# A change to a kernel

A Trainium2 kernel in Tile for eight cores. Each change is traced through the code before it is run; then its result is given, and at the end why.

## The inputs

From the reference program:

~~~python
kernel_name = 'mk_adaln_d1_jaxref_r8_1c12f7'
~~~

The reference program's inputs, by name, type and shape, before any split over the cores:

~~~text
L0_attn_hidden_states: bfloat16 [4, 512, 256]
L0_attn_Wq: bfloat16 [2048, 256]
L0_attn_bq: bfloat16 [2048]
L0_attn_Wk: bfloat16 [2048, 256]
L0_attn_bk: bfloat16 [2048]
L0_attn_Wv: bfloat16 [2048, 256]
L0_attn_bv: bfloat16 [2048]
L0_attn_Wo: bfloat16 [256, 2048]
L0_attn_bo: bfloat16 [256]
L0_ffn_W_fc: bfloat16 [1024, 256]
L0_ffn_W_proj: bfloat16 [256, 1024]
L0_c: bfloat16 [4, 256]
L0_wmod: bfloat16 [256, 1536]
~~~

## The kernel

This version passes the check below.

~~~python
import numpy as np
import ml_dtypes
from concourse import mybir
import concourse.bass as bass
from concourse.libnrt import (
    PhysicalAddress,
    get_dma_mask_from_physical,
    logical_to_physical_core_id,
)
from concourse.masks import make_identity
F = mybir.dt.float32
B = mybir.dt.bfloat16
A = mybir.AluOpType
AF = mybir.ActivationFunctionType
X = mybir.AxisListType.X
POOL = mybir.EngineType.Pool
PSUM = bass.MemoryType.PSUM
SC = 128.0 ** -0.5
CHUNKS = [(0, 1), (2, 3)]
ACT = mybir.EngineType.Activation
DVE = mybir.EngineType.DVE
PE = mybir.EngineType.PE
def input_shard_spec():
    all8 = ("core_a", "core_b", "hbm")
    bat = ("core_a", "core_b")
    return {
        "L0_attn_hidden_states": (bat, None, None),
        "L0_c": (bat, None),
        "L0_attn_Wq": ("hbm", None),
        "L0_attn_Wk": ("hbm", None),
        "L0_attn_Wv": ("hbm", None),
        "L0_attn_bq": ("hbm",),
        "L0_attn_bk": ("hbm",),
        "L0_attn_bv": ("hbm",),
        "L0_attn_Wo": (None, "hbm"),
        "L0_ffn_W_fc": (all8, None),
        "L0_ffn_W_proj": (None, all8),
    }
ORDER = """
TW11:T EXP:S TW00:T XN3:V F5:T XN1:V STB:G ETW11:V MOD:T ETW00:S XN2:V TW01:T XN0:V BIAS:T M1:V ETW01:S TA0:V HT0:T F3:T EH0:S HT1:T BQ:V F3:T EH1:V
TW10:T TB0:V TW20:T ETW10:S PJ01:T ETW20:S TA1:V TC0:G PJ11:T RAW010:S TB1:V RAW011:S TW30:T TC1:V TW21:T RAW110:S RT010:G RT011:V PJ10:T RAW111:S
ETW21:V ETW30:V GT:T RAW101:S RT110:V RAW100:S TT:T RT111:G GA:V TW31:T ETT:S PJ20:T ETW31:V GN:S RT101:V WV1:T RAW200:S GB:V RT100:G WO1:T RAW201:S
RO11:V PJ31:T EWV1:S GC:V RT201:V PJ30:T RAW310:S AG:G RO10:V RAW311:S GBO:G WV0:T RT200:V RAW301:S PJ00:T BB0:G RT311:V RAW300:S EWV0:V BB1:G PJ21:T
RAW001:S RT300:V RT301:G RAW000:S RT310:V WO0:T RAW211:S RT000:V VP1:T RAW210:S EWO0:V RT001:G VP0:T RT211:V EVP1:S RO00:V EVP0:S VP2:T RO20:V W20:V
RO31:G VP3:T RO30:V EVP2:S W21:V EVP3:S S_4:T RO01:V RT210:G F2:T EWO1:V S_0:T M_4:V BE:T X_4:S M_0:V F1:T RO21:V S_10:T X_0:S EBE:V F10:T R_4:V
M_10:V N_4:G S_1:T R_0:V X_10:S N_0:V T_0:T M_1:V S_2:T ET_0:S R_10:V N_10:V X_1:S C_0_0:T M_2:V T_4:T T_10:T EC_0_0:S R_1:V ET_4:V S_9:T X_2:S N_1:V
C_4_0:T M_9:V T_1:T F8:T ET_1:V X_9:S EC_4_0:V S_5:T R_2:V ET_10:V N_2:G C_1_0:T M_5:V S_6:T EC_1_0:S R_9:V C_10_0:T X_5:S M_6:V N_9:G T_2:T EC_10_0:V
X_6:S S_3:T ET_2:V R_5:V C_2_2:T M_3:V N_5:G S_7:T EC_2_2:V X_3:S T_9:T R_6:V M_7:V C_2_0:T N_6:G T_5:T EC_2_0:S S_8:T ET_9:S ET_5:V O01:T R_3:V M_8:V
X_7:S N_3:V O00:T X_8:S X00:V R_7:V N_7:V C_5_0:T ES0:V T_3:T SQ:S EC_5_0:V SW0:G T_7:T R_8:V ET_3:V C_9_0:T N_8:V T_6:T EC_9_0:S ET_7:V C_3_0:T X10:V
T_8:T ET_6:V EC_3_0:S LN0:V C_7_0:T F4:T ET_8:V EC_7_0:S LR0:G C_6_0:T X20:V F3:T EC_6_0:S HP00:T HP01:T C_8_0:T H200:V H201:S UP01:T EC_8_0:S UP00:T
RL01:S O10:T RL00:V HQ01:V HQ00:V O11:T ES1:S SW1:G FO0:T X01:V X11:V GP0:T LN1:V MS0:V LR1:S MR0:G LRI1:V X21:V FIN0:V HP11:T HP10:T H211:S H210:V
SEND0:G UP11:T UP10:T RL11:S F2:T RL10:S HQ11:V UP13:T HQ10:G UP12:T RL13:V F7:T RL12:S HQ13:V HQ12:V GP1:T FO1:T MS1:V MR1:S MRI1:V FIN1:V SEND1:G
"""
def _tables():
    d = np.arange(0, 128, 2, dtype=np.float32)
    inv = (1.0 / (np.float32(10000.0) ** (d / np.float32(128)))).astype(np.float32)
    fr = inv[:, None] * np.arange(512, dtype=np.float32)[None, :]
    cs = np.stack([np.cos(fr), np.sin(fr)], 1)
    cs = np.concatenate([cs, cs], 0).astype(ml_dtypes.bfloat16)
    sel = np.zeros((2, 128, 2), np.float32)
    sel[0, :, 0] = 1.0
    sel[1, :, 1] = 1.0
    return cs, sel
def kernel(tc, ins, outs):
    nc = tc.nc
    V, S, G, T = nc.vector, nc.scalar, nc.gpsimd, nc.tensor
    cs_np, sel_np = _tables()
    cs_d = nc.inline_tensor(cs_np, name="rope_tab")
    sel_d = nc.inline_tensor(sel_np, name="half_sel")
    x_d = ins["L0_attn_hidden_states"]
    Wq, Wk, Wv, Wo = (ins["L0_attn_W" + n] for n in "qkvo")
    bq, bk, bv, bo = (ins["L0_attn_b" + n] for n in "qkvo")
    Wfc, Wpj = ins["L0_ffn_W_fc"], ins["L0_ffn_W_proj"]
    c_d, wm_d = ins["L0_c"], ins["L0_wmod"]
    with (
        tc.tile_pool(name="const", bufs=1) as cp,
        tc.tile_pool(name="work", bufs=2) as wp,
        tc.tile_pool(name="pss", bufs=2, space=PSUM) as pS,
        tc.tile_pool(name="psp", bufs=2, space=PSUM) as pP,
        tc.tile_pool(name="psc", bufs=1, space=PSUM) as pC,
    ):
        x_sb = cp.tile([128, 4, 256], B, name="x_sb")
        x_r = x_d[0].rearrange("(c p) i -> p c i", p=128)
        cT = cp.tile([128, 2], B, name="cT")
        rows = cp.tile([24, 128], B, name="rows")
        wm = cp.tile([128, 2, 1536], B, name="wm")
        wm_r = wm_d[:, :].rearrange("(k p) j -> p k j", p=128)
        wqk = [cp.tile([128, 8, 256], B, name=n) for n in ("wq", "wk")]
        wv = cp.tile([128, 8, 256], B, name="wv")
        wo = cp.tile([128, 2, 1024], B, name="wo")
        wq_r = Wq[:, :].rearrange("(h d) i -> d h i", d=128)
        wk_r = Wk[:, :].rearrange("(h d) i -> d h i", d=128)
        wv_r = Wv[:, :].rearrange("(h d) i -> d h i", d=128)
        cs = cp.tile([128, 2, 512], B, name="cs")
        wfc = cp.tile([128, 256], B, name="wfc")
        wpj = cp.tile([128, 2, 128], B, name="wpj")
        bo_b = cp.tile([128, 256], B, name="bo_b")
        hbT = T.partition_id() % 2
        hbG = G.partition_id() % 2
        jnk = cp.tile([1, 2], F, name="jnk")
        wz = cp.tile([128, 128], B, name="wz")
        V.memset(jnk[:], 1.0)
        V.memset(wz[:], 0.0)
        S.activation(jnk[:, 0:1], jnk[:, 1:2], AF.Exp)
        nc.sync.dma_start(out=x_sb[:, 0:2], in_=x_r[:, 0:2])
        nc.scalar.dma_start(out=cT[:], in_=c_d[0].rearrange("(k p) -> p k", p=128), allow_slow_non_contiguous=True)
        nc.sync.dma_start(out=x_sb[:, 2:4], in_=x_r[:, 2:4])
        nc.scalar.dma_start(out=wqk[1][:, 0:4], in_=wk_r[:, 0:4])
        nc.sync.dma_start(out=wqk[0][:, 0:4], in_=wq_r[:, 0:4])
        nc.sync.dma_start(out=wm[:, :, 0:512], in_=wm_r[:, :, 0:512])
        nc.sync.dma_start(out=wfc[:], in_=Wfc[:, :])
        nc.sync.dma_start(out=wpj[:], in_=Wpj[:, :].rearrange("(k p) h -> p k h", p=128))
        nc.sync.dma_start(out=cs[:], in_=cs_d[:])
        nc.sync.dma_start(out=wqk[0][:, 4:8], in_=wq_r[:, 4:8])
        nc.sync.dma_start(out=wqk[1][:, 4:8], in_=wk_r[:, 4:8])
        nc.sync.dma_start(out=wv[:], in_=wv_r)
        nc.sync.dma_start(out=wm[:, :, 512:1536], in_=wm_r[:, :, 512:1536])
        nc.sync.dma_start(out=bo_b[:], in_=bo[:].rearrange("(o j) -> o j", o=1).to_broadcast([128, 256]))
        nc.sync.dma_start(out=wo[:], in_=Wo[:, :].rearrange("(k p) o -> p k o", p=128))
        every = cp.tile([128, 8, 512], B, name="every")
        recv = cp.tile([128, 2, 256], B, name="recv")
        fin = cp.tile([128, 2, 8, 256], B, name="fin")
        with (
            tc.manual_schedule(engines={PE, ACT, DVE, POOL}),
            tc.collective(replica_groups=[list(range(8))], shared_outs=[every[:], recv[:], fin[:]], sems=5) as cc,
        ):
            s_w, s_x, s_f = cc.sems[0], cc.sems[1:3], cc.sems[3:5]
            D = {}
            def task(name, *a):
                def deco(f):
                    D[name] = lambda e: f(e, *a)
                    return f
                return deco
            def copy(e, out, in_):
                {"V": V.tensor_copy, "S": S.copy, "G": G.tensor_copy}[e](out, in_)
            def affine(e, out, in_, scale, bias):
                if e == "S":
                    S.activation(out, in_, AF.Identity, bias=bias, scale=scale)
                else:
                    V.tensor_scalar(out, in_, scale, bias, A.mult, A.add)
            def tt(e, *a):
                (V if e == "V" else G).tensor_tensor(*a)
            hf = cp.tile([128, 4], F, name="hf")
            idt = cp.tile([128, 128], B, name="idt")
            msk = cp.tile([128, 128], B, name="msk")
            one1 = cp.tile([1, 128], B, name="one1")
            make_identity(nc, idt[:])
            for r0, bb in ((0, bq), (8, bk), (16, bv)):
                nc.gpsimd.dma_start(out=rows[r0 : r0 + 8, :], in_=bb[:].rearrange("(h d) -> h d", d=128))
            G.memset(hf[:], -0.5)
            G.memset(msk[:], 0.0)
            G.affine_select(out=msk[:], in_=msk[:], pattern=[[-1, 128]], compare_op=A.is_ge, fill=-1.0e9, base=0, channel_multiplier=1)
            G.memset(fin[:, :, 1:8].bitcast(F), 0.0)
            V.memset(one1[:], 1.0)
            def warm(n):
                wz_ps = pC.tile([128, 256], F, name="wz_ps", tag="op")
                for _ in range(n):
                    T.matmul(wz_ps[:, 0:128], wz[:], wz[:], start=True, stop=True)
            ce = cp.tile([128, 2], F, name="ce")
            sT = cp.tile([128, 2], B, name="sT")
            sTb = cp.tile([128, 2, 128], B, name="sTb")
            st = cp.tile([128, 4, 6], F, name="st")
            mv = cp.tile([128, 4, 2], F, name="mv")
            rs = cp.tile([128, 4], F, name="rs")
            nb = cp.tile([128, 4], F, name="nb")
            eps = cp.tile([128, 2], F, name="eps")
            V.memset(eps[:, 0:1], 1e-5)
            V.memset(eps[:, 1:2], 1.1920928955078125e-07)
            xn = cp.tile([128, 4, 256], B, name="xn")
            warm(36)
            S.activation(ce[:], cT[:], AF.Exp, scale=-1.0)
            for c in range(4):
                V.bn_stats(st[:, c], x_sb[:, c])
            for c in range(4):
                V.bn_aggr(mv[:, c], st[:, c])
            S.activation(rs[:], mv[:, :, 1], AF.Sqrt, bias=eps[:, 0:1])
            V.tensor_scalar(ce[:], ce[:], 1.0, None, A.add)
            V.reciprocal(ce[:], ce[:])
            V.tensor_tensor(sT[:], ce[:], cT[:], A.mult)
            V.reciprocal(rs[:], rs[:])
            V.scalar_tensor_tensor(nb[:], mv[:, :, 0], -1.0, rs[:], A.mult, A.mult)
            def xnorm(e, c):
                affine(e, xn[:, c], x_sb[:, c], rs[:, c : c + 1], nb[:, c : c + 1])
            for c in range(4):
                task(f"XN{c}", c)(xnorm)
            @task("EXP")
            def _(e):
                S.activation(jnk[:, 0:1], jnk[:, 1:2], AF.Exp)
            @task("SQ")
            def _(e):
                S.activation(jnk[:, 0:1], jnk[:, 1:2], AF.Sqrt)
            wT = cp.tile([128, 4, 2, 2, 2, 2, 64], B, name="wT")
            wvT = cp.tile([128, 2, 1024], B, name="wvT")
            woT = cp.tile([128, 8, 256], B, name="woT")
            t = {}
            def tw(e, p, wi):
                tp = t["tw", p, wi] = pP.tile([128, 2, 2, 2, 64], B, name="tp", tag="ptp")
                for k in range(2):
                    for h in range(2):
                        T.transpose(tp[:, k, h].rearrange("p a b -> p (a b)"), wqk[wi][:, 2 * p + h, 128 * k : 128 * k + 128], idt[:])
            def e_tw(e, p, wi):
                for k in range(2):
                    copy(e, wT[:, p, wi, k].rearrange("p two h d -> p h two d"), t["tw", p, wi][:, k])
            def wvt(e, half):
                tp = t["wv", half] = pP.tile([128, 2, 4, 128], B, name="tp", tag="ptp")
                for k in range(2):
                    for h in range(4):
                        T.transpose(tp[:, k, h], wv[:, 4 * half + h, 128 * k : 128 * k + 128], idt[:])
            def e_wvt(e, half):
                copy(e, wvT[:, :, 512 * half : 512 * half + 512], t["wv", half][:].rearrange("p k h d -> p k (h d)"))
            qk = cp.tile([128, 4, 2, 2, 512], B, name="qk")
            v_sb = cp.tile([128, 4, 1024], B, name="v_sb")
            hT = cp.tile([128, 2, 512], B, name="hT")
            m1 = cp.tile([128, 4], F, name="m1")
            bqk = cp.tile([128, 2, 8], F, name="bqk")
            bqs = cp.tile([128, 2, 8], F, name="bqs")
            bvb = cp.tile([128, 8], B, name="bvb")
            def pj(e, p, two):
                if ("raw", p) not in t:
                    for n in ("raw", "t1", "t2"):
                        t[n, p] = wp.tile([128, 2, 2, 512], B, name=n, tag=n, bufs=4)
                ps = t["pj", p, two] = pS.tile([128, 2, 512], F, name="pj", tag="sp")
                for wi in range(2):
                    for k in range(2):
                        T.matmul(ps[:, wi], wT[:, p, wi, k, two].rearrange("p h d -> p (h d)"), hT[:, k], start=(k == 0), stop=(k == 1))
            def raw(e, p, two, wi):
                out, in_ = t["raw", p][:, two, wi], t["pj", p, two][:, wi]
                if wi == 0:
                    affine(e, out, in_, SC, bqs[:, two, p : p + 1])
                elif e == "S":
                    S.activation(out, in_, AF.Identity, bias=bqk[:, two, 4 + p : 5 + p])
                else:
                    V.tensor_scalar(out, in_, bqk[:, two, 4 + p : 5 + p], None, A.add)
            def rt(e, p, two, n):
                tt(e, t[("t1", "t2")[n], p][:, two], t["raw", p][:, two], cs[:, n : n + 1].to_broadcast([128, 2, 512]), A.mult)
            def ro(e, p, two):
                tt(e, qk[:, p, two], t["t1", p][:, two], t["t2", p][:, 1 - two], A.add if two else A.subtract)
            def vp(e, c):
                ps = t["vp", c] = pS.tile([128, 2, 512], F, name="pv", tag="sp")
                for half in range(2):
                    for k in range(2):
                        T.matmul(ps[:, half], hT[:, k, 128 * c : 128 * c + 128], wvT[:, k, 512 * half : 512 * half + 512], start=(k == 0), stop=(k == 1))
            def e_vp(e, c):
                copy(e, v_sb[:, c], t["vp", c][:].rearrange("p a b -> p (a b)"))
            for p in range(4):
                for wi in range(2):
                    task(f"TW{p}{wi}", p, wi)(tw)
                    task(f"ETW{p}{wi}", p, wi)(e_tw)
                    for two in range(2):
                        task(f"RAW{p}{two}{wi}", p, two, wi)(raw)
                        task(f"RT{p}{two}{wi}", p, two, wi)(rt)
                for two in range(2):
                    task(f"PJ{p}{two}", p, two)(pj)
                    task(f"RO{p}{two}", p, two)(ro)
                task(f"VP{p}", p)(vp)
                task(f"EVP{p}", p)(e_vp)
            for half in range(2):
                task(f"WV{half}", half)(wvt)
                task(f"EWV{half}", half)(e_wvt)
            @task("BIAS")
            def _(e):
                m_ps = t["m"] = pC.tile([128, 256], F, name="m_ps", tag="cx")
                for two in range(2):
                    for hh in range(2):
                        T.matmul(m_ps[64 * hh : 64 * hh + 64, 16 + 8 * two : 24 + 8 * two], rows[:, 64 * two : 64 * two + 64], idt[0:24, hh:16:2], start=True, stop=True)
                T.matmul(m_ps[:, 32:40], rows[:], idt[0:24, 16:24], start=True, stop=True)
            @task("MOD")
            def _(e):
                m_ps = t["mod"] = pC.tile([128, 256], F, name="mod", tag="op")
                for j in range(4):
                    for k in range(2):
                        T.matmul(m_ps[:, j : j + 1], wm[:, k, 128 * j : 128 * j + 128], sT[:, k : k + 1], start=(k == 0), stop=(k == 1))
            def ht(e, k):
                t["h", k] = pP.tile([128, 512], B, name="h_ps", tag="ptp")
                for c in range(4):
                    T.transpose(t["h", k][:, 128 * c : 128 * c + 128], xn[:, c, 128 * k : 128 * k + 128], idt[:])
            @task("M1")
            def _(e):
                V.tensor_copy(m1[:, 0:2], t["mod"][:, 0:2])
                V.tensor_scalar(m1[:, 2:4], t["mod"][:, 2:4], 1.0, None, A.add)
            for k in range(2):
                task(f"HT{k}", k)(ht)
                @task(f"EH{k}", k)
                def _(e, k):
                    affine(e, hT[:, k], t["h", k][:], m1[:, 2 + k : 3 + k], m1[:, k : k + 1])
            @task("BQ")
            def _(e):
                mb = t["m"][:, 16:32].rearrange("p (a b) -> p a b", a=2)
                V.tensor_copy(bqk[:], mb)
                V.tensor_scalar(bqs[:], mb, SC, None, A.mult)
                V.tensor_copy(bvb[:], t["m"][:, 32:40])
            @task("STB")
            def _(e):
                copy(e, sTb[:], sT[:, :, None].to_broadcast([128, 2, 128]))
            tern = cp.tile([128, 2, 256], B, name="tern")
            mine = cp.tile([128, 512], B, name="mine")
            src = (wfc[:], wpj[:].rearrange("p k h -> p (k h)"))
            g4 = lambda a: a.rearrange("p (g e) -> p g e", g=4)
            def tern_a(e, n):
                s4 = wp.tile([128, 4], F, name="s4", tag="s4")
                sb = t["sb", n] = wp.tile([128, 4], B, name="sb4", tag="sb4")
                th = t["th", n] = wp.tile([128, 2, 4], F, name="th", tag="th")
                V.tensor_reduce(s4[:], g4(src[n]), X, A.add, apply_absolute_value=True)
                V.tensor_scalar(sb[:], s4[:], 1.0 / 64.0, 1e-8, A.mult, A.max)
                V.tensor_scalar(th[:, 0], sb[:], 0.501953125, None, A.mult)
                V.tensor_scalar(th[:, 1], sb[:], -0.501953125, None, A.mult)
            def tern_b(e, n):
                pos = t["pos", n] = wp.tile([128, 256], B, name="pos", tag="pos")
                neg = t["neg", n] = wp.tile([128, 256], B, name="neg", tag="neg")
                th = t["th", n]
                V.tensor_tensor(g4(pos[:]), g4(src[n]), th[:, 0, :, None].to_broadcast([128, 4, 64]), A.is_gt)
                V.tensor_tensor(g4(neg[:]), g4(src[n]), th[:, 1, :, None].to_broadcast([128, 4, 64]), A.is_lt)
            def tern_c(e, n):
                pos, neg, sb = t["pos", n], t["neg", n], t["sb", n]
                tt(e, pos[:], pos[:], neg[:], A.subtract)
                tt(e, g4(tern[:, n]), g4(pos[:]), sb[:, :, None].to_broadcast([128, 4, 64]), A.mult)
            for n in range(2):
                task(f"TA{n}", n)(tern_a)
                task(f"TB{n}", n)(tern_b)
                task(f"TC{n}", n)(tern_c)
            @task("TT")
            def _(e):
                t["tt"] = pP.tile([128, 4, 128], B, name="tt_ps", tag="ptp")
                for n in range(2):
                    for k in range(2):
                        T.transpose(t["tt"][:, 2 * n + k], tern[:, n, 128 * k : 128 * k + 128], idt[:])
            @task("ETT")
            def _(e):
                copy(e, mine[:], t["tt"][:].rearrange("p a b -> p (a b)"))
            @task("AG")
            def _(e):
                inc = cc.remote_dma_broadcast_einops(every[:], mine[:], remote_sem=s_w, repeat="R p f -> S p R f")
                cc.wait_inc(s_w, inc, acquire=[every[:]])
            gg = cp.tile([128, 2, 256], B, name="gg")
            m2 = cp.tile([128, 4], F, name="m2")
            gr = cp.tile([128, 512], F, name="gr")
            g2 = cp.tile([128, 512], F, name="g2")
            gm = cp.tile([128, 512], F, name="gm")
            be = cp.tile([1, 256], B, name="be")
            @task("GT")
            def _(e):
                g_ps = t["g"] = pS.tile([128, 2, 512], F, name="g_ps", tag="sp")
                for gi, j0 in ((0, 512), (1, 1280)):
                    for k in range(2):
                        T.matmul(g_ps[:, 0, 256 * gi : 256 * gi + 256], sTb[:, k], wm[:, k, j0 : j0 + 256], start=(k == 0), stop=(k == 1))
                for j in range(4):
                    for k in range(2):
                        T.matmul(g_ps[:, 1, j : j + 1], wm[:, k, 768 + 128 * j : 768 + 128 * j + 128], sT[:, k : k + 1], start=(k == 0), stop=(k == 1))
            @task("GN")
            def _(e):
                S.activation(gr[:], t["g"][:, 0], AF.Copy, scale=-1.0)
            @task("GA")
            def _(e):
                V.tensor_copy(m2[:, 0:2], t["g"][:, 1, 0:2])
                V.tensor_scalar(m2[:, 2:4], t["g"][:, 1, 2:4], 1.0, None, A.add)
                V.tensor_scalar(g2[:], t["g"][:, 0], 0.0, 2.0, A.is_ge, A.mult)
            @task("GB")
            def _(e):
                V.scalar_tensor_tensor(gm[:], t["g"][:, 0], 0.25, gr[:], A.max, A.max)
            @task("GC")
            def _(e):
                V.scalar_tensor_tensor(gg[:].rearrange("p a b -> p (a b)"), g2[:], 1.0, gm[:], A.subtract, A.mult)
            def wot(e, hh):
                tp = t["wo", hh] = pP.tile([128, 4, 256], B, name="tp", tag="ptp")
                for h in range(4):
                    for k in range(2):
                        T.transpose(tp[:, h, 128 * k : 128 * k + 128], wo[:, k, 128 * (4 * hh + h) : 128 * (4 * hh + h) + 128], idt[:])
            def e_wot(e, hh):
                V.tensor_tensor(woT[:, 4 * hh : 4 * hh + 4], t["wo", hh][:], gg[:, 0:1].to_broadcast([128, 4, 256]), A.mult)
            for hh in range(2):
                task(f"WO{hh}", hh)(wot)
                task(f"EWO{hh}", hh)(e_wot)
            @task("BE")
            def _(e):
                t["be"] = pC.tile([128, 256], F, name="be_ps", tag="cx")
                for h in range(8):
                    T.matmul(t["be"][0:1, 0:256], bvb[:, h : h + 1], woT[:, h], start=(h == 0), stop=(h == 7))
            @task("EBE")
            def _(e):
                copy(e, be[:], t["be"][0:1, 0:256])
            bases = [cp.tile([128, 256], F, name=f"base{ci}") for ci in range(2)]
            gbo = cp.tile([128, 256], F, name="gbo")
            w2g = cp.tile([128, 8, 256], B, name="w2g")
            @task("GBO")
            def _(e):
                tt(e, gbo[:], gg[:, 0], bo_b[:], A.mult)
            def base_b(e, ci):
                own = x_sb[:, bass.ds(hbG + CHUNKS[ci][0], 1)].rearrange("p o i -> p (o i)")
                G.tensor_tensor(bases[ci][:], own, gbo[:], A.add)
            for ci in range(2):
                task(f"BB{ci}", ci)(base_b)
            for h in range(2):
                @task(f"W2{h}", h)
                def _(e, h):
                    tt(e, w2g[:, 4 * h : 4 * h + 4], every[:, 4 * h : 4 * h + 4, 256:512], gg[:, 1:2].to_broadcast([128, 4, 256]), A.mult)
            ITEMS = [(1, 0, 2), (1, 2, 2), (0, 0, 4), (2, 0, 1), (2, 1, 1), (2, 2, 1), (2, 3, 1), (3, 0, 1), (3, 1, 1), (3, 2, 1), (3, 3, 1)]
            ct = [cp.tile([128, 2, 8, 128], B, name=f"ct{ci}") for ci in range(2)]
            def scores(e, i, j, p0, np_):
                w, nh, W = 128 * (j + 1), 2 * np_, 512 // np_
                sp = t["sp", i] = pS.tile([128, nh, W], F, name="sp", tag="sp")
                for q in range(np_):
                    p = p0 + q
                    for two in range(2):
                        for hh in range(2):
                            b0 = 64 * hh
                            T.matmul(sp[:, hh * np_ + q, 0:w], qk[b0 : b0 + 64, p, two, 0, 128 * j : 128 * j + 128], qk[b0 : b0 + 64, p, two, 1, 0:w], start=(two == 0), stop=False)
                    for hh in range(2):
                        T.matmul(sp[:, hh * np_ + q, 128 * j : w], idt[:], msk[:], start=False, stop=True)
            def rowmax(e, i, j, p0, np_):
                w, nh = 128 * (j + 1), 2 * np_
                t["nm", i] = wp.tile([128, 8], F, name="nm", tag="nm", bufs=11)
                V.tensor_reduce(t["nm", i][:, 0:nh], t["sp", i][:, :, 0:w], X, A.max, negate=True)
            def expo(e, i, j, p0, np_):
                w, nh, W = 128 * (j + 1), 2 * np_, 512 // np_
                P = t["P", i] = wp.tile([128, nh, W], B, name="P", tag="P", bufs=7)
                l = t["l", i] = wp.tile([128, 8], F, name="l", tag="l", bufs=11)
                for h in range(nh):
                    S.activation(P[:, h, 0:w], t["sp", i][:, h, 0:w], AF.Exp, bias=t["nm", i][:, h : h + 1], accum_out=l[:, h : h + 1])
            def recip(e, i, j, p0, np_):
                V.reciprocal(t["l", i][:, 0 : 2 * np_], t["l", i][:, 0 : 2 * np_])
            def norm(e, i, j, p0, np_):
                w, nh, W = 128 * (j + 1), 2 * np_, 512 // np_
                P, l = t["P", i], t["l", i]
                if e == "V":
                    for h in range(nh):
                        V.tensor_scalar(P[:, h, 0:w], P[:, h, 0:w], l[:, h : h + 1], None, A.mult)
                else:
                    G.tensor_tensor(P[:, :, 0:w], P[:, :, 0:w], l[:, 0:nh, None].to_broadcast([128, nh, w]), A.mult)
            def ptr(e, i, j, p0, np_):
                nh, nb = 2 * np_, j + 1
                tp = t["tp", i] = pP.tile([128, nh, 4 // np_, 128], B, name="ptp", tag="ptp")
                for h in range(nh):
                    for b in range(nb):
                        T.transpose(tp[:, h, b], t["P", i][:, h, 128 * b : 128 * b + 128], idt[:])
            def e_ptr(e, i, j, p0, np_):
                nh, nb = 2 * np_, j + 1
                t["PT", i] = wp.tile([128, nh, 4 // np_, 128], B, name="PT", tag="PT", bufs=5)
                copy(e, t["PT", i][:, :, 0:nb], t["tp", i][:, :, 0:nb])
            def av(e, i, j, p0, np_, q0):
                nq, nb = min(2, np_), j + 1
                cx = t["cx", i, q0] = pC.tile([128, 2 * nq, 128], F, name="cx", tag="cx")
                for q in range(nq):
                    for hh in range(2):
                        h = 2 * (p0 + q0 + q) + hh
                        for b in range(nb):
                            T.matmul(cx[:, 2 * q + hh], v_sb[:, b, 128 * h : 128 * h + 128], t["PT", i][:, hh * np_ + q0 + q, b], start=(b == 0), stop=(b == nb - 1))
            def e_av(e, i, j, p0, np_, q0):
                h0 = 2 * (p0 + q0)
                copy(e, ct[j // 2][:, j % 2, h0 : h0 + 2 * min(2, np_)], t["cx", i, q0][:])
            for i, it in enumerate(ITEMS):
                for n, f in (("S", scores), ("M", rowmax), ("X", expo), ("R", recip), ("N", norm), ("T", ptr), ("ET", e_ptr)):
                    task(f"{n}_{i}", i, *it)(f)
                for q0 in range(0, it[2], 2):
                    task(f"C_{i}_{q0}", i, *it, q0)(av)
                    task(f"EC_{i}_{q0}", i, *it, q0)(e_av)
            def out_proj(e, ci, own):
                op = t["op", ci, own] = pC.tile([128, 256], F, name="op", tag="cx" if own else "op")
                T.matmul(op[:], one1[:], be[:], start=True, stop=False)
                half = hbT if own else 1 - hbT
                for h in range(8):
                    T.matmul(op[:], ct[ci][:, bass.ds(half, 1), h].rearrange("p o d -> p (o d)"), woT[:, h], start=False, stop=(h == 7))
            def e_snd(e, ci):
                t["snd", ci] = wp.tile([128, 256], B, name="snd", tag="snd")
                copy(e, t["snd", ci][:], t["op", ci, 0][:])
            def x0f(e, ci):
                tt(e, bases[ci][:], t["op", ci, 1][:], bases[ci][:], A.add)
            def swap(e, ci):
                for arm in tc.SwitchCoreId([POOL], n=128):
                    pa = arm.pa
                    cc.remote_dma(recv[:, ci], t["snd", ci][:], remote_sem=s_x[ci], pid=pa.pnc ^ 1, routing_id=pa.rid, dma_engine_mask=get_dma_mask_from_physical(pa.phys, pa.phys ^ 1))
                cc.wait_inc(s_x[ci], 16, acquire=[recv[:, ci]])
            FCN = (4, 2)
            def x1f(e, ci):
                x1 = t["x1", ci] = wp.tile([128, 256], F, name="x1", tag="x1")
                tt(e, x1[:], bases[ci][:], recv[:, ci], A.add)
            def lnst(e, ci):
                st2 = wp.tile([128, 6], F, name="st2", tag="st2")
                mv2 = t["mv2", ci] = wp.tile([128, 2], F, name="mv2", tag="mv2")
                ve2 = t["ve2", ci] = wp.tile([128, 2], F, name="ve2", tag="ve2")
                V.bn_stats(st2[:], t["x1", ci][:])
                V.bn_aggr(mv2[:], st2[:])
                if ci == 0:
                    V.tensor_scalar(ve2[:, 0:1], mv2[:, 1:2], 1e-5, None, A.add)
            def rstd(e, ci, n):
                a = t[n, ci]
                if e == "S":
                    if n == "ve2":
                        S.activation(a[:, 1:2], t["mv2", ci][:, 1:2], AF.Sqrt, bias=eps[:, 0:1])
                    else:
                        S.activation(a[:, 1:2], a[:, 0:1], AF.Sqrt)
                else:
                    G.tensor_tensor(a[:, 1:2], a[:, 0:1], hf[:, 0:1], A.pow)
            def rinv(e, ci, n):
                a = t[n, ci]
                V.reciprocal(a[:, 1:2], a[:, 1:2])
            def x2f(e, ci):
                x2 = t["x2", ci] = wp.tile([128, 256], B, name="x2", tag="x2")
                V.tensor_scalar(x2[:], t["x1", ci][:], t["mv2", ci][:, 0:1], t["ve2", ci][:, 1:2], A.subtract, A.mult)
            def hp(e, ci, k):
                t["hp", ci, k] = pP.tile([128, 128], B, name="hp", tag="ptp")
                T.transpose(t["hp", ci, k][:], t["x2", ci][:, 128 * k : 128 * k + 128], idt[:])
                if ("h2", ci) not in t:
                    t["h2", ci] = wp.tile([128, 2, 128], B, name="h2", tag="h2")
            def e_hp(e, ci, k):
                affine(e, t["h2", ci][:, k], t["hp", ci, k][:], m2[:, 2 + k : 3 + k], m2[:, k : k + 1])
            def fc(e, ci, q):
                if ("hq", ci) not in t:
                    t["hq", ci] = wp.tile([128, 8, 128], B, name="hq", tag="hq")
                n = FCN[ci]
                up = t["up", ci, q] = pS.tile([128, n, 128], F, name="up", tag="sp")
                for r in range(n):
                    for k in range(2):
                        T.matmul(up[:, r], every[:, n * q + r, 128 * k : 128 * k + 128], t["h2", ci][:, k], start=(k == 0), stop=(k == 1))
            def relu(e, ci, q):
                rl = t["rl", ci, q] = wp.tile([128, FCN[ci], 128], B, name="rl", tag="rl", bufs=4)
                if e == "S":
                    S.activation(rl[:], t["up", ci, q][:], AF.Relu)
                else:
                    V.tensor_scalar(rl[:], t["up", ci, q][:], 0.0, None, A.max)
            def sqr(e, ci, q):
                rl, n = t["rl", ci, q], FCN[ci]
                tt(e, t["hq", ci][:, n * q : n * q + n], rl[:], rl[:], A.mult)
            def gram(e, ci):
                hq = t["hq", ci]
                t["gp", ci] = pC.tile([128, 128], F, name="gp", tag="cx")
                for r in range(8):
                    T.matmul(t["gp", ci][:], hq[:, r], hq[:, r], start=(r == 0), stop=(r == 7))
            def proj(e, ci):
                t["fo", ci] = pC.tile([128, 256], F, name="fo", tag="op")
                for r in range(8):
                    T.matmul(t["fo", ci][:], t["hq", ci][:, r], w2g[:, r], start=(r == 0), stop=(r == 7))
            def msq(e, ci):
                jk = wp.tile([128, 128], F, name="jk", tag="jk")
                sq = t["sq", ci] = wp.tile([128, 2], F, name="sq", tag="sq")
                V.tensor_tensor_reduce(jk[:], t["gp", ci][:], idt[:], 1.0 / 1024.0, 1.1920928955078125e-07, A.mult, A.add, sq[:, 0:1])
            def final(e, ci):
                V.scalar_tensor_tensor(fin[:, ci, 0], t["fo", ci][:], t["sq", ci][:, 1:2], t["x1", ci][:], A.mult, A.add)
            def send(e, ci):
                for arm in tc.SwitchCoreId([POOL], n=512):
                    pa, r = arm.pa, arm.logical % 8
                    b0 = arm.logical % 128 - r
                    phys = [logical_to_physical_core_id(b0 + q, arm.node_id_4, trn_type="TRN2") for q in range(8)]
                    t0 = PhysicalAddress.from_phys(phys[0])
                    if r:
                        cc.remote_dma(fin[:, ci, r], fin[:, ci, 0], remote_sem=s_f[ci], pid=t0.pnc, routing_id=t0.rid, dma_engine_mask=get_dma_mask_from_physical(pa.phys, t0.phys))
                    else:
                        n = sum(bin(get_dma_mask_from_physical(q, t0.phys)).count("1") for q in phys[1:])
                        cc.wait_inc(s_f[ci], n, acquire=[fin[:, ci]])
                j0 = CHUNKS[ci][0]
                o_r = outs[0].rearrange("b (c p) i -> p b c i", p=128)
                f_r = fin[:, ci].rearrange("p (b h) i -> p b h i", h=2)
                for h, eng in enumerate((nc.sync, nc.scalar if ci else nc.sync)):
                    eng.dma_start(out=o_r[:, :, j0 + h], in_=f_r[:, :, h])
            for ci in range(2):
                for n, f in (("ES", e_snd), ("X0", x0f), ("SW", swap), ("X1", x1f), ("LN", lnst), ("X2", x2f), ("GP", gram), ("FO", proj), ("MS", msq), ("FIN", final), ("SEND", send)):
                    task(f"{n}{ci}", ci)(f)
                for own in range(2):
                    task(f"O{ci}{own}", ci, own)(out_proj)
                for h in range(2):
                    task(f"HP{ci}{h}", ci, h)(hp)
                    task(f"H2{ci}{h}", ci, h)(e_hp)
                for q in range(8 // FCN[ci]):
                    task(f"UP{ci}{q}", ci, q)(fc)
                    task(f"RL{ci}{q}", ci, q)(relu)
                    task(f"HQ{ci}{q}", ci, q)(sqr)
                for n, a in (("LR", "ve2"), ("MR", "sq")):
                    task(f"{n}{ci}", ci, a)(rstd)
                    task(f"{n}I{ci}", ci, a)(rinv)
            for one in ORDER.split():
                name, e = one.split(":")
                if name in D:
                    D[name](e)
                else:
                    warm(int(name[1:]))
~~~

## The check

Each version is built for the chip and then run in the instruction-level simulator with its race detector on. The run must end, and the outputs must be finite and agree with the reference within bounds. A version can fail by a data race, a semaphore race, a deadlock, NaN or inf, wrong values, a read of memory that it has not written, or a refusal by the build. The simulator fills memory that was never written with NaN and refuses most reads of bytes that still belong to an earlier tile. Tile gives a tile its slot at its first write; tiles of one tag take their slots in the order in which the code first writes them, while other ready work may be reordered; a deadlock over slots is found when the kernel is built. The race detector takes semaphore waits and drains, with what follows from them, as order. Queue order serves between TensorE's matmuls and transposes, except in the row-tile case below; on another engine it does not order a compute instruction's write after an earlier compute instruction's read, whatever the distance. It also counts as data races, when nothing orders them, two engines on one PSUM bank and 32-partition quadrant, reads included; two matmuls from different row tiles of one tiling mode into one bank and quadrant; and two Pool instructions in which different Q7 cores both read or both write the same 16 partitions, the cores being counted from each operand's start partition. A wait on an engine's compute instruction covers its earlier compute instructions. Most reads of SBUF or PSUM bytes last written under another tensor's name are refused, padding included.

## Change 1, to the kernel above

~~~diff
--- before.py
+++ after.py
@@ -37,19 +37,20 @@
         "L0_ffn_W_proj": (None, all8),
     }
 ORDER = """
-TW11:T EXP:S TW00:T XN3:V F5:T XN1:V STB:G ETW11:V MOD:T ETW00:S XN2:V TW01:T XN0:V BIAS:T M1:V ETW01:S TA0:V HT0:T F3:T EH0:S HT1:T BQ:V F3:T EH1:V
-TW10:T TB0:V TW20:T ETW10:S PJ01:T ETW20:S TA1:V TC0:G PJ11:T RAW010:S TB1:V RAW011:S TW30:T TC1:V TW21:T RAW110:S RT010:G RT011:V PJ10:T RAW111:S
-ETW21:V ETW30:V GT:T RAW101:S RT110:V RAW100:S TT:T RT111:G GA:V TW31:T ETT:S PJ20:T ETW31:V GN:S RT101:V WV1:T RAW200:S GB:V RT100:G WO1:T RAW201:S
-RO11:V PJ31:T EWV1:S GC:V RT201:V PJ30:T RAW310:S AG:G RO10:V RAW311:S GBO:G WV0:T RT200:V RAW301:S PJ00:T BB0:G RT311:V RAW300:S EWV0:V BB1:G PJ21:T
-RAW001:S RT300:V RT301:G RAW000:S RT310:V WO0:T RAW211:S RT000:V VP1:T RAW210:S EWO0:V RT001:G VP0:T RT211:V EVP1:S RO00:V EVP0:S VP2:T RO20:V W20:V
-RO31:G VP3:T RO30:V EVP2:S W21:V EVP3:S S_4:T RO01:V RT210:G F2:T EWO1:V S_0:T M_4:V BE:T X_4:S M_0:V F1:T RO21:V S_10:T X_0:S EBE:V F10:T R_4:V
-M_10:V N_4:G S_1:T R_0:V X_10:S N_0:V T_0:T M_1:V S_2:T ET_0:S R_10:V N_10:V X_1:S C_0_0:T M_2:V T_4:T T_10:T EC_0_0:S R_1:V ET_4:V S_9:T X_2:S N_1:V
-C_4_0:T M_9:V T_1:T F8:T ET_1:V X_9:S EC_4_0:V S_5:T R_2:V ET_10:V N_2:G C_1_0:T M_5:V S_6:T EC_1_0:S R_9:V C_10_0:T X_5:S M_6:V N_9:G T_2:T EC_10_0:V
-X_6:S S_3:T ET_2:V R_5:V C_2_2:T M_3:V N_5:G S_7:T EC_2_2:V X_3:S T_9:T R_6:V M_7:V C_2_0:T N_6:G T_5:T EC_2_0:S S_8:T ET_9:S ET_5:V O01:T R_3:V M_8:V
-X_7:S N_3:V O00:T X_8:S X00:V R_7:V N_7:V C_5_0:T ES0:V T_3:T SQ:S EC_5_0:V SW0:G T_7:T R_8:V ET_3:V C_9_0:T N_8:V T_6:T EC_9_0:S ET_7:V C_3_0:T X10:V
-T_8:T ET_6:V EC_3_0:S LN0:V C_7_0:T F4:T ET_8:V EC_7_0:S LR0:G C_6_0:T X20:V F3:T EC_6_0:S HP00:T HP01:T C_8_0:T H200:V H201:S UP01:T EC_8_0:S UP00:T
-RL01:S O10:T RL00:V HQ01:V HQ00:V O11:T ES1:S SW1:G FO0:T X01:V X11:V GP0:T LN1:V MS0:V LR1:S MR0:G LRI1:V X21:V FIN0:V HP11:T HP10:T H211:S H210:V
-SEND0:G UP11:T UP10:T RL11:S F2:T RL10:S HQ11:V UP13:T HQ10:G UP12:T RL13:V F7:T RL12:S HQ13:V HQ12:V GP1:T FO1:T MS1:V MR1:S MRI1:V FIN1:V SEND1:G
+TW01:T EXP:S TW10:T XN0:V F5:T XN2:V STB:G ETW10:V MOD:T XN1:S XN3:V TW11:T ETW01:V BIAS:T ETW11:S BQ:V HT1:T M1:V EH1:V HT0:T F2:T EH0:V TW30:T TA0:V
+ETW30:S TW31:T PJ11:T ETW31:S TA1:V PJ31:T RAW111:S TB0:V RAW110:S TW00:T TB1:V TC0:G WV0:T RAW310:S PJ30:T ETW00:V RAW311:S EWV0:V RT111:G RT311:V
+PJ01:T RAW301:S RT310:V RAW300:S WO1:T RAW011:S RT301:V GT:T TC1:G RAW010:S RT300:V WV1:T GN:S RT011:V PJ00:T RO31:G EWV1:S GB:V GA:V RAW001:S TT:T
+F2:T RT010:V RAW000:S VP1:T RO30:G GC:V ETT:S RT001:V VP0:T EVP1:S GBO:V RO01:V TW20:T EVP0:S AG:G PJ10:T RT000:V RT110:G EWO1:V ETW20:S S_10:T
+RAW100:S RO00:V TW21:T RAW101:S M_10:V WO0:T ETW21:S RT100:G S_7:T EWO0:V X_10:S F3:T M_7:V BE:T W21:G W20:V PJ20:T X_7:S EBE:V RO10:V F3:T RAW200:S
+GBE:V PJ21:T R_7:V RT101:G R_10:V RAW201:S N_10:V RT200:V S_3:T RAW210:S T_10:T RAW211:S M_3:V BB0:G VP3:T RT210:V RT201:G X_3:S RT211:V F5:T RO11:V
+EVP3:S VP2:T RO20:V BB1:G RO21:V S_0:T EVP2:S N_7:G ET_10:V R_3:V S_2:T M_0:V N_3:V X_0:S T_7:T M_2:V T_3:T C_10_0:T ET_7:V X_2:S S_1:T R_0:V ET_3:V
+N_0:V C_7_0:T M_1:V T_0:T EC_7_0:S R_2:V S_9:T ET_0:V X_1:S N_2:G C_0_0:T M_9:V EC_10_0:S S_5:T R_1:V EC_0_0:V X_9:S N_1:G T_2:T M_5:V C_3_0:T S_4:T
+ET_2:V EC_3_0:S X_5:S R_9:V T_1:T M_4:V N_9:G C_2_2:T C_2_0:T EC_2_2:S ET_1:V S_8:T EC_2_0:S R_5:V C_1_0:T N_5:V X_4:S M_8:V T_9:T T_5:T EC_1_0:S
+S_6:T ET_9:V X_8:S O01:T R_4:V M_6:V N_4:G ET_5:V O00:T X_6:S X00:V R_8:V N_8:V T_4:T SQ:S ES0:V C_9_0:T R_6:V ET_4:V SW0:G T_8:T N_6:V C_5_0:T
+EC_9_0:S ET_8:V T_6:T EC_5_0:S C_4_0:T X10:V ET_6:V C_8_0:T EC_4_0:S LN0:V C_6_0:T EC_8_0:S EC_6_0:S LR0:G O10:T X20:V HP00:T HP01:T O11:T H200:V
+H201:S ES1:V SW1:G UP00:T X01:V UP01:T RL00:S X11:V F6:T RL01:S HQ00:V LN1:V GP00:T FO00:T HQ01:V LR1:S GP01:T LRI1:V X21:V FO01:T MS0:V HP10:T HP11:T
+MR0:G H210:S H211:V UP10:T FIN00:V UP11:T RL10:S F2:T SEND00:G RL11:S HQ10:V UP12:T HQ11:V UP13:T RL12:S GP10:T GP11:T RL13:S FO10:T HQ12:V FO11:T
+HQ13:V GP12:T GP13:T FO12:T MS1:V FO13:T MR1:S MRI1:V FIN10:V FIN11:V SEND10:G SEND11:G
 """
 def _tables():
     d = np.arange(0, 128, 2, dtype=np.float32)
@@ -108,11 +109,11 @@
         nc.scalar.dma_start(out=wqk[1][:, 0:4], in_=wk_r[:, 0:4])
         nc.sync.dma_start(out=wqk[0][:, 0:4], in_=wq_r[:, 0:4])
         nc.sync.dma_start(out=wm[:, :, 0:512], in_=wm_r[:, :, 0:512])
+        nc.sync.dma_start(out=wqk[1][:, 4:8], in_=wk_r[:, 4:8])
+        nc.sync.dma_start(out=wqk[0][:, 4:8], in_=wq_r[:, 4:8])
+        nc.sync.dma_start(out=cs[:], in_=cs_d[:])
         nc.sync.dma_start(out=wfc[:], in_=Wfc[:, :])
         nc.sync.dma_start(out=wpj[:], in_=Wpj[:, :].rearrange("(k p) h -> p k h", p=128))
-        nc.sync.dma_start(out=cs[:], in_=cs_d[:])
-        nc.sync.dma_start(out=wqk[0][:, 4:8], in_=wq_r[:, 4:8])
-        nc.sync.dma_start(out=wqk[1][:, 4:8], in_=wk_r[:, 4:8])
         nc.sync.dma_start(out=wv[:], in_=wv_r)
         nc.sync.dma_start(out=wm[:, :, 512:1536], in_=wm_r[:, :, 512:1536])
         nc.sync.dma_start(out=bo_b[:], in_=bo[:].rearrange("(o j) -> o j", o=1).to_broadcast([128, 256]))
@@ -122,9 +123,9 @@
         fin = cp.tile([128, 2, 8, 256], B, name="fin")
         with (
             tc.manual_schedule(engines={PE, ACT, DVE, POOL}),
-            tc.collective(replica_groups=[list(range(8))], shared_outs=[every[:], recv[:], fin[:]], sems=5) as cc,
+            tc.collective(replica_groups=[list(range(8))], shared_outs=[every[:], recv[:], fin[:]], sems=6) as cc,
         ):
-            s_w, s_x, s_f = cc.sems[0], cc.sems[1:3], cc.sems[3:5]
+            s_w, s_x, s_f = cc.sems[0], cc.sems[1:3], cc.sems[3:6]
             D = {}
             def task(name, *a):
                 def deco(f):
@@ -143,7 +144,6 @@
             hf = cp.tile([128, 4], F, name="hf")
             idt = cp.tile([128, 128], B, name="idt")
             msk = cp.tile([128, 128], B, name="msk")
-            one1 = cp.tile([1, 128], B, name="one1")
             make_identity(nc, idt[:])
             for r0, bb in ((0, bq), (8, bk), (16, bv)):
                 nc.gpsimd.dma_start(out=rows[r0 : r0 + 8, :], in_=bb[:].rearrange("(h d) -> h d", d=128))
@@ -151,9 +151,8 @@
             G.memset(msk[:], 0.0)
             G.affine_select(out=msk[:], in_=msk[:], pattern=[[-1, 128]], compare_op=A.is_ge, fill=-1.0e9, base=0, channel_multiplier=1)
             G.memset(fin[:, :, 1:8].bitcast(F), 0.0)
-            V.memset(one1[:], 1.0)
             def warm(n):
-                wz_ps = pC.tile([128, 256], F, name="wz_ps", tag="op")
+                wz_ps = pC.tile([128, 256], F, name="wz_ps", tag="cx")
                 for _ in range(n):
                     T.matmul(wz_ps[:, 0:128], wz[:], wz[:], start=True, stop=True)
             ce = cp.tile([128, 2], F, name="ce")
@@ -266,7 +265,7 @@
                 T.matmul(m_ps[:, 32:40], rows[:], idt[0:24, 16:24], start=True, stop=True)
             @task("MOD")
             def _(e):
-                m_ps = t["mod"] = pC.tile([128, 256], F, name="mod", tag="op")
+                m_ps = t["mod"] = pC.tile([128, 256], F, name="mod", tag="cx")
                 for j in range(4):
                     for k in range(2):
                         T.matmul(m_ps[:, j : j + 1], wm[:, k, 128 * j : 128 * j + 128], sT[:, k : k + 1], start=(k == 0), stop=(k == 1))
@@ -336,7 +335,7 @@
             gr = cp.tile([128, 512], F, name="gr")
             g2 = cp.tile([128, 512], F, name="g2")
             gm = cp.tile([128, 512], F, name="gm")
-            be = cp.tile([1, 256], B, name="be")
+            be = cp.tile([128, 256], F, name="be")
             @task("GT")
             def _(e):
                 g_ps = t["g"] = pS.tile([128, 2, 512], F, name="g_ps", tag="sp")
@@ -374,16 +373,19 @@
             def _(e):
                 t["be"] = pC.tile([128, 256], F, name="be_ps", tag="cx")
                 for h in range(8):
-                    T.matmul(t["be"][0:1, 0:256], bvb[:, h : h + 1], woT[:, h], start=(h == 0), stop=(h == 7))
+                    T.matmul(t["be"][:], bvb[:, h : h + 1].to_broadcast([128, 128]), woT[:, h], start=(h == 0), stop=(h == 7))
             @task("EBE")
             def _(e):
-                copy(e, be[:], t["be"][0:1, 0:256])
+                copy(e, be[:], t["be"][:])
             bases = [cp.tile([128, 256], F, name=f"base{ci}") for ci in range(2)]
             gbo = cp.tile([128, 256], F, name="gbo")
             w2g = cp.tile([128, 8, 256], B, name="w2g")
             @task("GBO")
             def _(e):
                 tt(e, gbo[:], gg[:, 0], bo_b[:], A.mult)
+            @task("GBE")
+            def _(e):
+                tt(e, gbo[:], gbo[:], be[:], A.add)
             def base_b(e, ci):
                 own = x_sb[:, bass.ds(hbG + CHUNKS[ci][0], 1)].rearrange("p o i -> p (o i)")
                 G.tensor_tensor(bases[ci][:], own, gbo[:], A.add)
@@ -454,14 +456,13 @@
                     task(f"C_{i}_{q0}", i, *it, q0)(av)
                     task(f"EC_{i}_{q0}", i, *it, q0)(e_av)
             def out_proj(e, ci, own):
-                op = t["op", ci, own] = pC.tile([128, 256], F, name="op", tag="cx" if own else "op")
-                T.matmul(op[:], one1[:], be[:], start=True, stop=False)
+                op = t["op", ci, own] = pC.tile([128, 256], F, name="op", tag="cx")
                 half = hbT if own else 1 - hbT
                 for h in range(8):
-                    T.matmul(op[:], ct[ci][:, bass.ds(half, 1), h].rearrange("p o d -> p (o d)"), woT[:, h], start=False, stop=(h == 7))
+                    T.matmul(op[:], ct[ci][:, bass.ds(half, 1), h].rearrange("p o d -> p (o d)"), woT[:, h], start=(h == 0), stop=(h == 7))
             def e_snd(e, ci):
                 t["snd", ci] = wp.tile([128, 256], B, name="snd", tag="snd")
-                copy(e, t["snd", ci][:], t["op", ci, 0][:])
+                tt(e, t["snd", ci][:], t["op", ci, 0][:], be[:], A.add)
             def x0f(e, ci):
                 tt(e, bases[ci][:], t["op", ci, 1][:], bases[ci][:], A.add)
             def swap(e, ci):
@@ -470,6 +471,7 @@
                     cc.remote_dma(recv[:, ci], t["snd", ci][:], remote_sem=s_x[ci], pid=pa.pnc ^ 1, routing_id=pa.rid, dma_engine_mask=get_dma_mask_from_physical(pa.phys, pa.phys ^ 1))
                 cc.wait_inc(s_x[ci], 16, acquire=[recv[:, ci]])
             FCN = (4, 2)
+            PARTS = ((slice(0, 128),), (slice(0, 64), slice(64, 128)))
             def x1f(e, ci):
                 x1 = t["x1", ci] = wp.tile([128, 256], F, name="x1", tag="x1")
                 tt(e, x1[:], bases[ci][:], recv[:, ci], A.add)
@@ -520,40 +522,48 @@
             def sqr(e, ci, q):
                 rl, n = t["rl", ci, q], FCN[ci]
                 tt(e, t["hq", ci][:, n * q : n * q + n], rl[:], rl[:], A.mult)
-            def gram(e, ci):
-                hq = t["hq", ci]
-                t["gp", ci] = pC.tile([128, 128], F, name="gp", tag="cx")
-                for r in range(8):
+            def gram(e, ci, q):
+                n, hq = FCN[ci], t["hq", ci]
+                if ("gp", ci) not in t:
+                    t["gp", ci] = pC.tile([128, 128], F, name="gp", tag="cx")
+                for r in range(n * q, n * q + n):
                     T.matmul(t["gp", ci][:], hq[:, r], hq[:, r], start=(r == 0), stop=(r == 7))
-            def proj(e, ci):
-                t["fo", ci] = pC.tile([128, 256], F, name="fo", tag="op")
-                for r in range(8):
+            def proj(e, ci, q):
+                n = FCN[ci]
+                if ("fo", ci) not in t:
+                    t["fo", ci] = pC.tile([128, 256], F, name="fo", tag="cx")
+                for r in range(n * q, n * q + n):
                     T.matmul(t["fo", ci][:], t["hq", ci][:, r], w2g[:, r], start=(r == 0), stop=(r == 7))
             def msq(e, ci):
                 jk = wp.tile([128, 128], F, name="jk", tag="jk")
                 sq = t["sq", ci] = wp.tile([128, 2], F, name="sq", tag="sq")
                 V.tensor_tensor_reduce(jk[:], t["gp", ci][:], idt[:], 1.0 / 1024.0, 1.1920928955078125e-07, A.mult, A.add, sq[:, 0:1])
-            def final(e, ci):
-                V.scalar_tensor_tensor(fin[:, ci, 0], t["fo", ci][:], t["sq", ci][:, 1:2], t["x1", ci][:], A.mult, A.add)
-            def send(e, ci):
+            def final(e, ci, u):
+                pr = PARTS[ci][u]
+                V.scalar_tensor_tensor(fin[pr, ci, 0], t["fo", ci][pr], t["sq", ci][pr, 1:2], t["x1", ci][pr], A.mult, A.add)
+            def send(e, ci, u):
+                pr, sem = PARTS[ci][u], s_f[ci + u]
                 for arm in tc.SwitchCoreId([POOL], n=512):
                     pa, r = arm.pa, arm.logical % 8
                     b0 = arm.logical % 128 - r
                     phys = [logical_to_physical_core_id(b0 + q, arm.node_id_4, trn_type="TRN2") for q in range(8)]
                     t0 = PhysicalAddress.from_phys(phys[0])
                     if r:
-                        cc.remote_dma(fin[:, ci, r], fin[:, ci, 0], remote_sem=s_f[ci], pid=t0.pnc, routing_id=t0.rid, dma_engine_mask=get_dma_mask_from_physical(pa.phys, t0.phys))
+                        cc.remote_dma(fin[pr, ci, r], fin[pr, ci, 0], remote_sem=sem, pid=t0.pnc, routing_id=t0.rid, dma_engine_mask=get_dma_mask_from_physical(pa.phys, t0.phys))
                     else:
                         n = sum(bin(get_dma_mask_from_physical(q, t0.phys)).count("1") for q in phys[1:])
-                        cc.wait_inc(s_f[ci], n, acquire=[fin[:, ci]])
+                        cc.wait_inc(sem, n, acquire=[fin[pr, ci]])
                 j0 = CHUNKS[ci][0]
                 o_r = outs[0].rearrange("b (c p) i -> p b c i", p=128)
                 f_r = fin[:, ci].rearrange("p (b h) i -> p b h i", h=2)
                 for h, eng in enumerate((nc.sync, nc.scalar if ci else nc.sync)):
-                    eng.dma_start(out=o_r[:, :, j0 + h], in_=f_r[:, :, h])
+                    eng.dma_start(out=o_r[pr, :, j0 + h], in_=f_r[pr, :, h])
             for ci in range(2):
-                for n, f in (("ES", e_snd), ("X0", x0f), ("SW", swap), ("X1", x1f), ("LN", lnst), ("X2", x2f), ("GP", gram), ("FO", proj), ("MS", msq), ("FIN", final), ("SEND", send)):
+                for n, f in (("ES", e_snd), ("X0", x0f), ("SW", swap), ("X1", x1f), ("LN", lnst), ("X2", x2f), ("MS", msq)):
                     task(f"{n}{ci}", ci)(f)
+                for u in range(len(PARTS[ci])):
+                    task(f"FIN{ci}{u}", ci, u)(final)
+                    task(f"SEND{ci}{u}", ci, u)(send)
                 for own in range(2):
                     task(f"O{ci}{own}", ci, own)(out_proj)
                 for h in range(2):
@@ -563,6 +573,8 @@
                     task(f"UP{ci}{q}", ci, q)(fc)
                     task(f"RL{ci}{q}", ci, q)(relu)
                     task(f"HQ{ci}{q}", ci, q)(sqr)
+                    task(f"GP{ci}{q}", ci, q)(gram)
+                    task(f"FO{ci}{q}", ci, q)(proj)
                 for n, a in (("LR", "ve2"), ("MR", "sq")):
                     task(f"{n}{ci}", ci, a)(rstd)
                     task(f"{n}I{ci}", ci, a)(rinv)
~~~

### Trace

1. The hunks in order.
   - ORDER is replaced wholesale. It has a new task order, new names `GBE`, `GPcq`, `FOcq`, `FINcu`, `SENDcu`, and warm-up runs F2, F3, F5, F6.
   - The input DMAs for `wqk`, `cs`, `wfc`, `wpj` change place on the sync queue.
   - `sems=6`, `s_f = cc.sems[3:6]`.
   - `one1` and its memset go.
   - `warm`, `MOD`, `out_proj` and `proj` move from tag `op` to tag `cx` in pool `pC`.
   - `be` becomes [128,256] fp32. `BE` writes 128 partitions from a broadcast stationary operand. `EBE` copies all of it.
   - `GBE` adds `be` into `gbo`.
   - `out_proj` loses the bias matmul, and `start` moves to h == 0. `e_snd` adds `be`.
   - `gram` and `proj` are split by q. `final` and `send` are split by partition halves for ci = 1, with semaphore `s_f[ci + u]`.
   - Task registration follows these splits.

2. DMA reorder. Destinations and sources are the same, with one tile region per transfer, and Tile tracks the waits for readers such as `tw` on `wqk`. No byte loses its writer. This closes at once.

3. Semaphores. `s_f` has 3 entries. ci=0,u=0 uses index 0; ci=1,u=0 uses 1; ci=1,u=1 uses 2. All differ, and each wait has one sender group. For n, each of seven senders uses the mask from its own core to `t0`, and the root sums the same masks. Index 2 exists because the slice ends at 6. No shared semaphore appears.

4. The halves. `PARTS[1]` gives partitions 0-63 and 64-127. In `final`, the inputs `t["fo",ci][pr]`, `sq[pr]` and `x1[pr]` share the start partition 64 of the output, so start quadrants agree. The DMA out takes `o_r[pr,...]` with the same `pr` on both sides. Closed for shape and partitions.

5. `be`. `T.matmul(t["be"][:], bvb[:, h:h+1].to_broadcast([128,128]), woT[:, h], ...)` contracts over 128 partitions and yields the same row on every output partition, 256 fp32 = 1 KiB of one bank. `EBE` writes all 256 columns. `GBE` on G is `gbo + be` from SBUF, after `GBO:V` and `EBE:V`, and before `BB0:G` and `BB1:G`. In `e_snd`, `ES0:V` and `ES1:V` read one PSUM tensor and one SBUF tensor, and a VectorE instruction may take one from PSUM. The own half receives the bias through `bases`, the sent half through `snd`. Each chunk's partial sum keeps a bias on both sides, as `one1` gave it before. Closed.

6. How many slots has tag `cx`? The pool line `tc.tile_pool(name="psc", bufs=1, space=PSUM) as pC` sits between the first hunk, which ends at old line 55, and the second, which starts at old line 108. The second hunk's offset is just the one line that ORDER gained. The line therefore stays: `bufs=1`. Before, `pC` had two tags, `op` and `cx`, with one bank each. Now everything is tag `cx`, one slot, one bank. PSUM use falls: `sp` 2 × 2 banks, `ptp` 2 × 1, `cx` 1, so 7 of 8. Space is not a concern. Lifetimes are.

7. Lifetimes at the start, with one slot. The `cx` writers on T come in the order `warm(36)`, F5, MOD, BIAS. The `wz_ps` tiles have no reader, so their slot frees after their matmuls. MOD then takes the slot with `t["mod"]`, read only by M1 (`V.tensor_copy(m1[:, 0:2], t["mod"][:, 0:2])` and the next line). BIAS next asks for the slot for `m_ps`, read by BQ.

8. Question: can M1 run before BIAS? The ORDER text reads `MOD:T XN1:S XN3:V TW11:T ETW01:V BIAS:T ETW11:S BQ:V HT1:T M1:V`. On V, BQ stands ahead of M1. `tc.manual_schedule(engines={PE, ACT, DVE, POOL})` names DVE and PE, so the V sequence is that of the list: ETW01, BQ, M1. BQ reads `t["m"][:, 16:32]`, so it needs BIAS. BIAS needs the slot that `mod` holds until M1. M1 is behind BQ. The chain is BIAS → M1 → BQ → BIAS, a closed cycle. In the old ORDER, MOD was in `op` and BIAS in `cx`, so the two tiles never competed.

9. Does anything else free `mod` early? Its release depends on all its accessors, and M1 is the only reader. EH1 and EH0 wait on `m1`, also behind M1. No other line lets BIAS proceed.

10. The later places. `C_2_2:T C_2_0:T EC_2_2:S EC_2_0:S`: C_2_0 waits on T until EC_2_2 runs on S. S reaches EC_2_2 after `X_5`, whose inputs come from earlier T work, so this pair merely stalls. `O01:T` with `O00:T` waits for `X00:V`. V work ahead of X00 (ET_5 and before) needs only earlier T tasks, so that also stalls without a cycle. `O10`, `O11`: O11 waits for `ES1:S`-listed work, now `ES1:V`, after `H200:V`, which needs HP00. HP00 precedes O11 on T. No cycle.

11. The tail. `GP00:T FO00:T ... GP01:T ... FO01:T MS0:V`. `gram` allocates `gp` once for ci = 0 at GP00, and it lives until MS0 reads it. `proj` allocates `fo` at FO00 in the same single slot. FO00 on T needs `gp` released, hence MS0. MS0 needs GP01 (r = 4 to 7, `stop=(r == 7)`), which is behind FO00 on T. That is a second cycle, within one queue's order, independent of the V order of step 8. The same holds for ci = 1: `GP10:T GP11:T ... FO10:T ... GP12:T`, where `gp` is open until MS1, after GP13.

12. Weighing. The semaphores, halves, bias movement and operands trace clean. One bank for tag `cx` fails on every schedule that respects the manual order: first at MOD/BIAS/BQ/M1, again at GP00/FO00. It is a wait over slots, which is found when the kernel is built, before any value is computed. The forecast is a deadlock.

Verdict before the run: it deadlocks (chance of passing: 3 in 100).

### Result

The version deadlocked.

~~~text
concourse.bass_interp.DeadlockException: Deadlock detected!
Tile m_ps_296 (needed by I-297, InstMatmult from kernel.py::264) is waiting for a slot of tag 'cx' of pool 'psc' (bufs=1); all of that tag's slots are held by mod_278.
If the tiles on a line above must be live at the same time, raise bufs= for their tag or give some of them another tag.
Core 0, ins I-298, InstMatmult from kernel.py::264 deadlocked waiting for instruction I-297, InstMatmult from kernel.py::264 to start in instruction I-298
Core 0, ins I-299, InstMatmult from kernel.py::264 deadlocked waiting for instruction I-297, InstMatmult from kernel.py::264 to start in instruction I-299
Core 0, ins I-301, InstMatmult from kernel.py::265 deadlocked waiting for instruction I-300, InstMatmult from kernel.py::264 to start in instruction I-301
Core 0, ins I-301, InstMatmult from kernel.py::265 deadlocked waiting for instruction I-298, InstMatmult from kernel.py::264 to start in instruction I-301
Core 0, ins I-301, InstMatmult from kernel.py::265 deadlocked waiting for instruction I-299, InstMatmult from kernels/tile_own_9
~~~

## Trying a fix

Steps 6 to 8 found it: `m_ps_296`, first written by I-297 in `BIAS`, wants the only slot of `cx` (`bufs=1`), held by `mod_278`. The message is cut at its end. Restoring the lost slot also separates step 11's `gp` and `fo`.

~~~diff
--- before.py
+++ after.py
@@ -79,5 +79,5 @@
         tc.tile_pool(name="pss", bufs=2, space=PSUM) as pS,
         tc.tile_pool(name="psp", bufs=2, space=PSUM) as pP,
-        tc.tile_pool(name="psc", bufs=1, space=PSUM) as pC,
+        tc.tile_pool(name="psc", bufs=2, space=PSUM) as pC,
     ):
         x_sb = cp.tile([128, 4, 256], B, name="x_sb")
~~~

Two slots let `mod` and `m_ps` live together, and later `gp` and `fo`. Walking `ORDER`, no more than two `cx` tiles are ever open, and each further one follows a listed evacuation. PSUM comes to 4 banks for `sp`, 2 for `ptp` and 2 for `cx`, exactly 8. The remaining risks are the broadcast stationary operand in `BE` and a race in the new order or the split sends; the walk shows neither, so a pass is expected. Chance of passing: 90 in 100.

The patched version passed the check.

The pass confirms that two slots suffice for the build and this check; it was not run on a chip. The patch cures the slot fault. It adds no wait and takes back nothing of what the change set out to do. The two banks equal what `op` and `cx` took before. `gp` with `fo` was not tested apart, and the printed lines show no other place to mend.

## Why change 1 failed

Two rules decide it: by the check's description, tiles of one tag get their slots in the order in which the code first writes them; and Tile frees a slot only after every instruction that accesses its holder, readers included. The pool line supplies the count. Before the change `MOD` used tag `op` and `BIAS` tag `cx`, one slot each, so neither waited for the other. The old list also put `M1:V` before `BQ:V`; the new one puts `BQ:V` first. With one shared slot `BIAS` waits for `M1`, `M1` stands behind `BQ` on V, and `BQ` needs `BIAS`.

On a chip. The build stops while the instructions are being ordered, so no program exists and nothing reaches a chip.

The trace in hindsight. The forecast was right. Steps 6 to 8 decided it, and the message confirms the slot count and the holder.

One detail is false: step 5 puts `GBE` on G, while the new ORDER lists `GBE:V`. Its operands are all in SBUF, and it still stands after `EBE:V` and before `BB0:G` and `BB1:G`, so the forecast does not turn on it.

The second cycle of step 11 follows from the code, but the failing run reported only the earlier one. In the patched version `gp` and `fo` get separate slots.

Step 10 missed another cycle: with one slot `C_7_0` waits until `EC_10_0:S` frees the slot of `C_10_0`, and `EC_10_0:S` stands behind `EC_7_0:S`, which needs `C_7_0`. No run reported it either, and two slots remove it.

To carry over. When tiles of two tags are merged into one tag, or a manual order is rewritten, count the tiles of that tag live at once. For each new allocation that finds no free slot, check that no access of the holder that must finish first depends on the new tile's first write, whether through its data or through the order of any engine's queue.
